# Spectral convolution by cosine transforms, residual normalisation and codebook lookup

A Trainium2 kernel in raw Bass, and a series of changes to it. Each change is traced through the code, then its result is given.

Phase A streams 256 two-channel groups through SBUF, takes truncated cosine transforms on PE with ACT emptying PSUM, and gathers mean and variance on the Vector engine. A middle phase scales the kept modes, multiplies them by the weights on PE and stores the mixed modes to DRAM. Phase B walks the groups again with NT = 16 steps each: PE inverts the transform, adds `x` and scores 64-element rows against codeword pairs. ACT normalises and applies a ReLU, the Vector engine picks the best pair and the codeword inside it, and Pool gathers table rows and adds the codeword to the output. Each engine runs its own program several groups ahead or behind, and explicit semaphore counts order every shared buffer.

## The inputs

The reference program's inputs, by name, type and shape:

~~~text
x: float32 [8, 64, 256, 256]
L0_conv_weights1: float32 [64, 64, 32, 32]
L0_conv_weights2: float32 [64, 64, 32, 32]
L1_conv_embeddings: float32 [64, 1024]
~~~

## The kernel

This version passes the check below.

~~~python
from contextlib import ExitStack
import numpy as np
import concourse.bass as bass
from concourse import mybir
ALU = mybir.AluOpType
ACT = mybir.ActivationFunctionType
AX_X = mybir.AxisListType.X
F32 = mybir.dt.float32
F16 = mybir.dt.float16
I32 = mybir.dt.int32
U32 = mybir.dt.uint32
RMAX = bass.bass_isa.ReduceOp.max
P = 128
B, C, H, W = 8, 64, 256, 256
CG = 2
NG = B * C // CG
U = 8
NI = NG // U
T2 = H // P
MX, MY = 64, 32
HALF = MX // 2 * MY
CH = 128
NCH = HALF // CH
KX = CH // MY
CB = 512 // C
NB = MY // CB
WI = 16
WO = C // WI
D = 64
K = 1024
NP = K // 2
NT = CG * H * W // D // P
ROW = 3 * D + 4
DC = float((2 * (H - 1)) * (2 * (W - 1)))
EPS = 1e-5
E_SCALE = 2.0 ** 14
Y_SCALE = 2.0 ** 7
ONE = 2.0 ** 15
class Group:
    def __init__(self, i, r):
        self.i, self.r = i, r
        self.n = U * i + r
        self.buf8, self.buf4, self.buf2 = r % 8, r % 4, r % 2
    def visit(self, size):
        return U // size * self.i + self.r // size
    def exists(self):
        return not isinstance(self.n, int) or 0 <= self.n < NG
class Pair:
    def __init__(self, i, r):
        self.i, self.r = i, r
        self.n = U // 2 * i + r
        self.buf4, self.buf2 = r % 4, r % 2
    def visit(self, size):
        return U // 2 // size * self.i + self.r // size
    def exists(self):
        return not isinstance(self.n, int) or 0 <= self.n < NG // 2
    def group(self, half):
        return Group(self.i, 2 * self.r + half)
def need(eng, sem, count):
    if not isinstance(count, int) or count > 0:
        eng.wait_ge(sem, count)
def program(nc, x, w1, w2, emb, c_fh, c_fw, c_ih, c_iw, c_id, c_gm, c_rm, out):
    spec = nc.dram_tensor("spec", [B, C, MX * MY], F32, kind="Internal").ap()
    mixed = nc.dram_tensor("mixed", [NG, MX, CG * MY], F32, kind="Internal").ap()
    table = nc.dram_tensor("table", [NP, ROW], F32, kind="Internal").ap()
    x_g = x.rearrange("b (g i) (p t) w -> (b g) p i (t w)", i=CG, t=T2)
    out_g = out.rearrange("b (g i) (p t) w -> (b g) p i (t w)", i=CG, t=T2)
    spec_g = spec.rearrange("b (g i) (x y) -> (b g) x i y", i=CG, y=MY)
    spec_c = spec.rearrange("b c m -> c b m")
    mixed_b = mixed.rearrange("(b g) x f -> b g x f", b=B)
    w_m = [w.rearrange("i o x y -> i o (x y)") for w in (w1, w2)]
    with ExitStack() as ctx:
        def sb(name, shape, dt=F32):
            return ctx.enter_context(nc.sbuf_tensor(name, shape, dt))
        def sem(name):
            return ctx.enter_context(nc.semaphore(name))
        bank = [ctx.enter_context(nc.psum_tensor(f"bank{n}", [P, 512], F32)) for n in range(6)]
        conv = ctx.enter_context(nc.psum_tensor("conv", [P, T2, 512], F32))
        bank += [conv[:, t] for t in range(T2)]
        fh = sb("fh", [P, T2, MX])
        fw = sb("fw", [P, 2, MY])
        ih = sb("ih", [MX, T2 * P])
        iw = sb("iw", [CG * MY, CG * W])
        ident = sb("ident", [P, P])
        gmask = sb("gmask", [P, C // CG])
        rmask = sb("rmask", [P, 3])
        avg = sb("avg", [P, P])
        ones = sb("ones", [D, P])
        mhalf = sb("mhalf", [P, B])
        avg_all = sb("avg_all", [P, P])
        consts = ((fh, c_fh), (fw, c_fw), (ih, c_ih), (iw, c_iw), (ident, c_id), (gmask, c_gm), (rmask, c_rm))
        E = sb("E", [P, NP, 2])
        S = sb("S", [P, 2, NP])
        S2 = sb("S2", [P, 2, NP])
        eh = sb("eh", [P, 2, NP], F16)
        el = sb("el", [P, 2, NP], F16)
        part = sb("part", [P, 2, NP], F16)
        tb = sb("tb", [P, 4, ROW])
        tsq = sb("tsq", [P, 4, 2, D])
        tnorm = sb("tnorm", [P, 4, 2])
        sc = sb("sc", [P, 9])
        amax0, amax, inv_a, inv_s, ymul, ymulh, bscale, escale, ymuln = (sc[:, n:n + 1] for n in range(9))
        X = sb("X", [P, 8, CG * T2 * W])
        st = sb("st", [P, U, 2, 6])
        mvs = sb("mvs", [P, U, 2])
        mv_all = sb("mv_all", [P, NG, 2])
        dev_all = sb("dev_all", [P, NG])
        mean_all = sb("mean_all", [P, NG])
        sel8 = sb("sel8", [P, B, C // CG])
        v_c = sb("v_c", [P, B])
        r_c = sb("r_c", [P, B])
        m_c = sb("m_c", [P, B])
        dc_fix = sb("dc_fix", [C, B])
        Us = sb("Us", [2 * MX, 2, 512])
        UTs = sb("UTs", [P, 2, 512])
        Fs = sb("Fs", [2 * MX, 4, CG * MY])
        arena = sb("arena", [P, 2 * C * CH])
        Wc = arena[:].rearrange("p (v o m) -> p v o m", v=2, o=C)
        taken = [0]
        def from_arena(*dims):
            size = int(np.prod(dims))
            taken[0] += size
            assert taken[0] <= 2 * C * CH
            names = "abc"[:len(dims)]
            return arena[:, taken[0] - size:taken[0]].rearrange(
                f"p ({' '.join(names)}) -> p {' '.join(names)}", **dict(zip(names, dims)))
        Xc = sb("Xc", [P, 2, B, CH])
        Xb = sb("Xb", [P, 2, CH, 2 * B])
        Oc = sb("Oc", [P, 2, C, MY])
        M = sb("M", [MX, 2, CG * MY])
        Ts = sb("Ts", [CG * MY, T2 * P])
        sums = sb("sums", [P, 2])
        squares = sb("squares", [P, CG * T2 * W], F16)
        small = sb("small", [P, 8])
        delta2, ve, rs, rr, rrn, nb = (small[:, n:n + 1] for n in range(6))
        mean1 = sb("mean1", [P, 2])
        YS = sb("YS", [P, NT, 2 * D], F16)
        Y = from_arena(4, NT, D)
        t1 = sb("t1", [P, 2, NT, P], F16)
        t2 = sb("t2", [P, 2, NT, P], F16)
        R = from_arena(4, NP)
        Fm = from_arena(4, NP)
        mx = sb("mx", [P, 4])
        idx = sb("idx", [P, 2, NT, 8], U32)
        q = from_arena(2, NT, ROW)
        prod = from_arena(NT, D)
        dot = sb("dot", [P, NT])
        odd = sb("odd", [P, NT], I32)
        consts_in = sem("consts_in")
        emb_in = sem("emb_in")
        held = {n: sem(f"held_{n}") for n in ("pe", "act", "dve", "pool", "sp")}
        dve_step = sem("dve_step")
        ids_ready = sem("ids_ready")
        amax_in = sem("amax_in")
        amax_all = sem("amax_all")
        esq_in = sem("esq_in")
        esq_done = sem("esq_done")
        tab_tr = sem("tab_tr")
        tab_ready = sem("tab_ready")
        tab_out = sem("tab_out")
        codes_ready = sem("codes_ready")
        xa_in = [sem(f"xa_in{n}") for n in range(U)]
        a_h, a_u, a_tr, a_ut, a_w, a_f = (sem(n) for n in ("a_h", "a_u", "a_tr", "a_ut", "a_w", "a_f"))
        a_bn, a_mv, a_mvc = (sem(n) for n in ("a_bn", "a_mv", "a_mvc"))
        fs_out = [sem(f"fs_out{n}") for n in range(4)]
        s_mean, s_dev, s_var, s_ve, s_rstd = (sem(n) for n in ("s_mean", "s_dev", "s_var", "s_ve", "s_rstd"))
        w_in = [sem(f"w_in{n}") for n in range(2)]
        xs_in = [sem(f"xs_in{n}") for n in range(2)]
        m_x, m_mm, m_ev = (sem(n) for n in ("m_x", "m_mm", "m_ev"))
        o_out = [sem(f"o_out{n}") for n in range(2)]
        x_in = [sem(f"x_in{n}") for n in range(8)]
        m_in = [sem(f"m_in{n}") for n in range(2)]
        y_out = [sem(f"y_out{n}") for n in range(8)]
        gath = [sem(f"gath{n}") for n in range(4)]
        b_inv, b_t, b_conv, b_x1, b_sq, b_st, b_delta2, b_ve, b_rs, b_rr, b_nb = (
            sem("b_" + n) for n in "inv t conv x1 sq st delta2 ve rs rr nb".split())
        b_y, b_yl, b_sc, b_rl, b_ttr, b_mi, b_p, b_red, b_sel, b_pr, b_fin = (
            sem("b_" + n) for n in "y yl sc rl ttr mi p red sel pr fin".split())
        turned = [sem(f"turned{n}") for n in range(2)]
        t2_in = [sem(f"t2_in{n}") for n in range(2)]
        def hold(eng, name, count):
            if not isinstance(count, int):
                eng.sem_inc(held[name], 1)
        block = ctx.enter_context(nc.Block())
        @block.sync
        def _(sp):
            sp.dma_start(E[0:D], emb.rearrange("d (j e) -> d j e", e=2)).then_inc(emb_in, 16)
            sp.dma_start(E[D:P], emb.rearrange("d (j e) -> d j e", e=2)).then_inc(emb_in, 16)
            for tile, src in consts:
                sp.dma_start(tile[:], src).then_inc(consts_in, 16)
            def load_weights(c, v, outs=slice(0, C)):
                for n in range(2):
                    sp.dma_start(Wc[64 * n:64 * n + 64, v, outs],
                                 w_m[n][:, outs, bass.ds(c * CH, CH)]).then_inc(w_in[v], 16)
            def group_a(g):
                if g.r % 2 == 0:
                    need(sp, a_h, Pair(g.i, g.r // 2).n - 3)
                    hold(sp, "sp", g.n)
                need(sp, a_bn, g.n - 7)
                sp.dma_start(X[:, g.buf8].rearrange("p (i f) -> p i f", i=CG), x_g[g.n]).then_inc(xa_in[g.buf8], 16)
            def store_a(p):
                need(sp, a_f, p.n + 1)
                hold(sp, "sp", p.n)
                for half in range(2):
                    sp.dma_start(spec_g[p.group(half).n],
                                 Fs[half * MX:(half + 1) * MX, p.buf4].rearrange("x (i y) -> x i y", i=CG)
                                 ).then_inc(fs_out[p.buf4], 16)
            def body_a(i):
                for r in range(U):
                    group_a(Group(i, r))
                    if r % 2 == 1 and Pair(i, r // 2 - 5).exists():
                        store_a(Pair(i, r // 2 - 5))
            body_a(0)
            body_a(1)
            for v in range(2):
                load_weights(v, v, slice(0, WO))
            with sp.Fori(2, WI + 1) as i:
                body_a(i)
                for v in range(2):
                    load_weights(v, v, bass.ds((i - 1) * WO, WO))
            with sp.Fori(WI + 1, NI) as i:
                body_a(i)
            for r in range(-1, U // 2):
                store_a(Pair(NI - 1, r))
            sp.wait_ge(tab_ready, 1)
            sp.dma_start(table.rearrange("(c p) w -> p c w", p=P), tb[:]).then_inc(tab_out, 16)
            for n in range(4):
                sp.wait_ge(fs_out[n], 32 * NI)
            def load_m(i, v):
                c = 2 * i + v
                need(sp, m_x, c - 1)
                for n in range(2):
                    sp.dma_start(Xc[64 * n:64 * n + 64, v],
                                 spec_c[:, :, bass.ds(c * CH + n * HALF, CH)]).then_inc(xs_in[v], 16)
                if not (isinstance(i, int) and i == 0):
                    need(sp, m_mm, NB * (c - 1))
                    load_weights(c, v)
            load_m(0, 0)
            load_m(0, 1)
            with sp.Fori(1, NCH // 2) as i:
                for v in range(2):
                    load_m(i, v)
            def load_x(g):
                need(sp, y_out[g.buf8], 16 * g.visit(8))
                sp.dma_start(X[:, g.buf8].rearrange("p (i f) -> p i f", i=CG), x_g[g.n]).then_inc(x_in[g.buf8], 16)
            def load_modes(g):
                need(sp, b_inv, g.n - 1)
                sp.dma_start(M[:, g.buf2], mixed[g.n]).then_inc(m_in[g.buf2], 16)
            def store_y(g):
                need(sp, b_fin, g.n + 1)
                sp.dma_start(out_g[g.n], X[:, g.buf8].rearrange("p (i f) -> p i f", i=CG)).then_inc(y_out[g.buf8], 16)
            sp.wait_ge(a_h, NG // 2)
            sp.wait_ge(a_bn, NG)
            for r in range(5):
                load_x(Group(0, r))
            for n in range(2):
                sp.wait_ge(o_out[n], 32 * KX * (NCH // 2))
            for r in range(3):
                load_modes(Group(0, r))
            def turn_y(g):
                need(sp, b_yl, g.n + 1)
                hold(sp, "sp", g.n)
                need(sp, b_sc, NT * (g.n - 1))
                hold(sp, "sp", g.n)
                sp.dma_start_transpose(t1[:, g.buf2], YS[:].rearrange("p k f -> p (k f)")).then_inc(turned[g.buf2], 16)
            def copy_yh(g):
                need(sp, turned[g.buf2], 16 * (g.visit(2) + 1))
                sp.dma_start(t2[0:D, g.buf2], t1[0:D, g.buf2]).then_inc(t2_in[g.buf2], 16)
            load_modes(Group(0, 3))
            turn_y(Group(0, 0))
            copy_yh(Group(0, 0))
            def body(i):
                for r in range(U):
                    if Group(i, r + 5).exists():
                        load_x(Group(i, r + 5))
                    if Group(i, r + 4).exists():
                        load_modes(Group(i, r + 4))
                    if Group(i, r + 1).exists():
                        turn_y(Group(i, r + 1))
                        copy_yh(Group(i, r + 1))
                    if Group(i, r - 1).exists():
                        store_y(Group(i, r - 1))
            body(0)
            with sp.Fori(1, NI - 1) as i:
                body(i)
            body(NI - 1)
            store_y(Group(NI - 1, U - 1))
            for n in range(U):
                sp.wait_ge(y_out[n], 16 * NI)
        @block.tensor
        def _(pe):
            pe.wait_ge(consts_in, 16 * len(consts))
            pe.wait_ge(ids_ready, 1)
            pe.wait_ge(esq_in, 1)
            for e in range(2):
                last = nc.tensor.matmul(bank[e][:], ones[:], S2[0:D, e], start=True, stop=True)
            last.then_inc(esq_done, 1)
            for c in range(4):
                for e in range(2):
                    last = nc.tensor.transpose(bank[2][:, (2 * c + e) * D:(2 * c + e + 1) * D],
                                               E[0:D, c * P:(c + 1) * P, e], ident[0:D, 0:D])
            last.then_inc(tab_tr, 1)
            pe.wait_ge(codes_ready, 1)
            def dct_h(p):
                for half in range(2):
                    g = p.group(half)
                    need(pe, xa_in[g.buf8], 16 * (g.visit(8) + 1))
                need(pe, a_u, p.n - 1)
                for t in range(T2):
                    for half in range(2):
                        xg = X[:, p.group(half).buf8].rearrange("p (i t w) -> p t i w", i=CG, t=T2)
                        last = nc.tensor.matmul(bank[p.buf2][half * MX:(half + 1) * MX], fh[:, t], xg[:, t],
                                                start=t == 0, stop=t == T2 - 1, tile_position=(0, half * MX))
                last.then_inc(a_h, 1)
            def turn(p):
                need(pe, a_u, p.n + 1)
                need(pe, a_ut, p.n - 1)
                for wc in range(2):
                    for i in range(CG):
                        last = nc.tensor.transpose(bank[2 + p.buf2][:, (2 * wc + i) * P:(2 * wc + i + 1) * P],
                                                   Us[:, p.buf2, i * W + wc * P:i * W + (wc + 1) * P], ident[:])
                last.then_inc(a_tr, 1)
            def dct_w(p):
                need(pe, a_ut, p.n + 1)
                need(pe, a_f, p.n - 1)
                for i in range(CG):
                    for wc in range(2):
                        last = nc.tensor.matmul(bank[4 + p.buf2][:, i * MY:(i + 1) * MY],
                                                UTs[:, p.buf2, (2 * wc + i) * P:(2 * wc + i + 1) * P],
                                                fw[:, wc], start=wc == 0, stop=wc == 1)
                last.then_inc(a_w, 1)
            def body_a(i):
                for r in range(U // 2):
                    dct_h(Pair(i, r))
                    if Pair(i, r - 2).exists():
                        dct_w(Pair(i, r - 2))
                    if Pair(i, r - 1).exists():
                        turn(Pair(i, r - 1))
            body_a(0)
            with pe.Fori(1, NI) as i:
                body_a(i)
            dct_w(Pair(NI - 1, U // 2 - 2))
            turn(Pair(NI - 1, U // 2 - 1))
            dct_w(Pair(NI - 1, U // 2 - 1))
            pe.wait_ge(a_mvc, NI)
            nc.tensor.matmul(bank[6][:, 0:NG], avg[:], mv_all[:, :, 0], start=True, stop=True).then_inc(s_mean, 1)
            pe.wait_ge(s_dev, 1)
            nc.tensor.matmul(bank[7][:, 0:NG], avg[:], dev_all[:], start=True, stop=True).then_inc(s_var, 1)
            pe.wait_ge(a_ut, NG // 2)
            pe.wait_ge(a_f, NG // 2)
            def mix(i, v):
                c = 2 * i + v
                need(pe, w_in[v], 32 * (WI + i))
                need(pe, m_x, c + 1)
                for bk in range(NB):
                    need(pe, m_ev, NB * (c - 2) + bk + 1)
                    hold(pe, "pe", i)
                    for j in range(KX):
                        for n in range(CB):
                            m = j * MY + bk * CB + n
                            last = nc.tensor.matmul(bank[NB * v + bk][32 * j:32 * j + 2 * B, n * C:(n + 1) * C],
                                                    Xb[:, v, m], Wc[:, v, :, m], start=True, stop=True,
                                                    tile_position=(0, 32 * j))
                    last.then_inc(m_mm, 1)
            mix(0, 0)
            mix(0, 1)
            with pe.Fori(1, NCH // 2) as i:
                for v in range(2):
                    mix(i, v)
            pe.wait_ge(m_ev, NB * NCH)
            def inverse_h(g):
                need(pe, m_in[g.buf2], 16 * (g.visit(2) + 1))
                need(pe, b_x1, g.n)
                hold(pe, "pe", g.n)
                nc.tensor.matmul(conv[0:CG * MY, 1, 0:T2 * P], M[:, g.buf2], ih[:], start=True,
                                 stop=True).then_inc(b_inv, 1)
            def add_x(g, t):
                if t == 0:
                    need(pe, x_in[g.buf8], 16 * (g.visit(8) + 1))
                    need(pe, b_t, g.n + 1)
                    need(pe, b_ve, g.n)
                    hold(pe, "pe", g.n)
                xg = X[:, g.buf8].rearrange("p (i t w) -> p t i w", i=CG, t=T2)
                nc.tensor.matmul(conv[:, t].rearrange("p (i w) -> p i w", i=CG), ident[:], xg[:, t],
                                 start=True, stop=False)
            def inverse_w(g, t):
                nc.tensor.matmul(conv[:, t], Ts[:, t * P:(t + 1) * P], iw[:],
                                 start=False, stop=True).then_inc(b_conv, 1)
            def statistics(g):
                need(pe, b_sq, g.n + 1)
                nc.tensor.matmul(conv[:, 0, 0:2], avg_all[:], sums[:], start=True, stop=True).then_inc(b_st, 1)
            def scores(g, k):
                n = NT * g.n + k
                if k == 0:
                    need(pe, t2_in[g.buf2], 16 * (g.visit(2) + 1))
                    hold(pe, "pe", g.n)
                need(pe, b_ttr, n - 3)
                need(pe, b_rl, n - 1)
                for rows, tile, codes in ((P, t1, eh), (D + 3, t2, el)):
                    for e in range(2):
                        last = nc.tensor.matmul(bank[4 + k % 2 if e else k % 4][:], tile[0:rows, g.buf2, k],
                                                codes[0:rows, e], start=rows == P, stop=rows != P)
                last.then_inc(b_sc, 1)
            def body_b(i):
                for r in range(U):
                    g, three, four = Group(i, r), Group(i, r + 3), Group(i, r + 4)
                    for k in range(NT):
                        scores(g, k)
                        if three.exists():
                            if k == 1:
                                add_x(three, 0)
                            if k == 2:
                                inverse_w(three, 0)
                            if k == 3:
                                add_x(three, 1)
                            if k == 4:
                                inverse_w(three, 1)
                            if k == 10:
                                statistics(three)
                        if four.exists() and k == 13:
                            inverse_h(four)
            for r in range(3):
                inverse_h(Group(0, r))
                for t in range(T2):
                    add_x(Group(0, r), t)
                    inverse_w(Group(0, r), t)
                statistics(Group(0, r))
            inverse_h(Group(0, 3))
            body_b(0)
            with pe.Fori(1, NI - 1) as i:
                body_b(i)
            body_b(NI - 1)
        @block.scalar
        def _(act):
            def take_u(p):
                need(act, a_h, p.n + 1)
                need(act, a_tr, p.n - 1)
                nc.scalar.copy(Us[:, p.buf2], bank[p.buf2][:]).then_inc(a_u, 1)
            def take_ut(p):
                need(act, a_tr, p.n + 1)
                need(act, a_w, p.n - 1)
                hold(act, "act", p.n)
                nc.scalar.copy(UTs[:, p.buf2], bank[2 + p.buf2][:]).then_inc(a_ut, 1)
            def take_f(p):
                need(act, a_w, p.n + 1)
                need(act, fs_out[p.buf4], 32 * p.visit(4))
                nc.scalar.copy(Fs[:, p.buf4], bank[4 + p.buf2][:, 0:CG * MY]).then_inc(a_f, 1)
            def body_a(i):
                for r in range(U // 2):
                    take_u(Pair(i, r))
                    if Pair(i, r - 2).exists():
                        take_f(Pair(i, r - 2))
                    if Pair(i, r - 1).exists():
                        take_ut(Pair(i, r - 1))
            body_a(0)
            with act.Fori(1, NI) as i:
                body_a(i)
            take_f(Pair(NI - 1, U // 2 - 2))
            take_ut(Pair(NI - 1, U // 2 - 1))
            take_f(Pair(NI - 1, U // 2 - 1))
            def take_mix(i, v):
                c = 2 * i + v
                need(act, o_out[v], 32 * KX * i)
                for bk in range(NB):
                    need(act, m_mm, NB * c + bk + 1)
                    nc.scalar.copy(Oc[:, v, :, CB * bk:CB * (bk + 1)].rearrange("p o m -> p m o"),
                                   bank[NB * v + bk][:].rearrange("p (m o) -> p m o", m=CB)).then_inc(m_ev, 1)
                act.wait_ge(m_ev, NB * (c + 1))
                for n in range(2):
                    for j in range(KX):
                        act.dma_start(mixed_b[:, :, bass.ds(c * KX + j + n * MX // 2, 1)],
                                      Oc[32 * j + n * B:32 * j + (n + 1) * B, v].rearrange(
                                          "b (g i) y -> b g (i y)", i=CG).unsqueeze(2)).then_inc(o_out[v], 16)
            take_mix(0, 0)
            take_mix(0, 1)
            with act.Fori(1, NCH // 2) as i:
                for v in range(2):
                    take_mix(i, v)
            def take_t(g):
                need(act, b_inv, g.n + 1)
                need(act, b_conv, T2 * g.n)
                nc.scalar.copy(Ts[:], conv[0:CG * MY, 1, 0:T2 * P]).then_inc(b_t, 1)
            def take_x(g):
                need(act, b_conv, T2 * (g.n + 1))
                need(act, b_st, g.n)
                hold(act, "act", g.n)
                nc.scalar.activation(X[:, g.buf8].rearrange("p (i t w) -> p t i w", i=CG, t=T2),
                                     conv[:].rearrange("p t (i w) -> p t i w", i=CG), ACT.Identity,
                                     accum_out=sums[:, 0:1]).then_inc(b_x1, 1)
            def square_sum(g):
                need(act, b_x1, g.n + 1)
                nc.scalar.activation(squares[:], X[:, g.buf8], ACT.Square, scale=-1.0,
                                     bias=mean_all[:, bass.ds(g.n, 1)], accum_out=sums[:, 1:2]).then_inc(b_sq, 1)
            def delta2_of(g):
                need(act, b_st, g.n + 1)
                need(act, b_ve, g.n)
                hold(act, "act", g.n)
                nc.scalar.copy(mean1[:, g.buf2:g.buf2 + 1], conv[:, 0, 0:1])
                nc.scalar.activation(delta2, conv[:, 0, 0:1], ACT.Square, scale=-1.0,
                                     bias=mean_all[:, bass.ds(g.n, 1)]).then_inc(b_delta2, 1)
            def scale_of(g):
                need(act, b_rs, g.n + 1)
                need(act, b_y, g.n)
                hold(act, "act", g.n)
                nc.scalar.activation(rr, rs, ACT.Identity, scale=ymul)
                nc.scalar.activation(rrn, rs, ACT.Identity, scale=ymuln).then_inc(b_rr, 1)
            def bias_of(g):
                need(act, b_rr, g.n + 1)
                nc.scalar.activation(nb, mean1[:, g.buf2:g.buf2 + 1], ACT.Identity, scale=rrn).then_inc(b_nb, 1)
            def high_half(g):
                need(act, b_nb, g.n + 1)
                need(act, turned[1 - g.buf2], 16 * Group(g.i, g.r + 1).visit(2))
                hold(act, "act", g.n)
                xg = X[:, g.buf8].rearrange("p (k d) -> p k d", d=D)
                nc.scalar.activation(YS[:, :, 0:D], xg, ACT.Identity, bias=nb, scale=rr)
            def normalise(g):
                need(act, b_p, g.n - 3)
                xg = X[:, g.buf8].rearrange("p (k d) -> p k d", d=D)
                nc.scalar.activation(Y[:, g.buf4], xg, ACT.Identity, bias=nb, scale=rr).then_inc(b_y, 1)
            def relu(g, k):
                n = NT * g.n + k
                need(act, b_sc, n + 1)
                need(act, b_ttr, n - 3)
                nc.scalar.activation(R[:, k % 4], bank[4 + k % 2][:], ACT.Relu).then_inc(b_rl, 1)
            def body_b(i):
                for r in range(U):
                    g, one, two, three = (Group(i, r + n) for n in range(4))
                    for k in range(NT):
                        relu(g, k)
                        if one.exists():
                            if k == 1:
                                high_half(one)
                            if k == 3:
                                normalise(one)
                        if two.exists():
                            if k == 13:
                                scale_of(two)
                            if k == 14:
                                bias_of(two)
                        if three.exists():
                            if k == 0:
                                take_t(three)
                            if k == 6:
                                take_x(three)
                            if k == 8:
                                square_sum(three)
                            if k == 11:
                                delta2_of(three)
            act.wait_ge(codes_ready, 1)
            for r in range(3):
                take_t(Group(0, r))
                take_x(Group(0, r))
                square_sum(Group(0, r))
                delta2_of(Group(0, r))
                if r < 2:
                    scale_of(Group(0, r))
                    bias_of(Group(0, r))
                if r == 0:
                    high_half(Group(0, 0))
                    normalise(Group(0, 0))
            body_b(0)
            with act.Fori(1, NI - 1) as i:
                body_b(i)
            body_b(NI - 1)
        @block.vector
        def _(dve):
            steps = [0]
            def then(ins):
                steps[0] += 1
                ins.then_inc(dve_step, 1)
                dve.wait_ge(dve_step, steps[0])
            V = nc.vector
            for n in range(8):
                V.memset(bank[n][:], 0.0)
            V.memset(avg[:], 1.0 / P)
            V.memset(avg_all[:], 1.0 / (P * CG * T2 * W))
            V.memset(ones[:], 1.0)
            V.memset(mhalf[:], -0.5)
            V.memset(t2[D:P], ONE)
            V.memset(Xb[:], 0.0)
            V.memset(tb[:], 0.0)
            dve.wait_ge(consts_in, 16 * len(consts))
            dve.sem_inc(ids_ready, 1)
            dve.wait_ge(emb_in, 32)
            Ef = E[:].rearrange("p j e -> p (j e)")
            V.tensor_reduce(amax0, Ef, AX_X, ALU.max, apply_absolute_value=True).then_inc(amax_in, 1)
            V.tensor_tensor(S2[:].rearrange("p e j -> p j e"), E[:], E[:], ALU.mult).then_inc(esq_in, 1)
            dve.wait_ge(amax_all, 1)
            then(V.tensor_scalar(amax, amax, 1e-30, None, ALU.max))
            then(V.reciprocal(inv_a, amax))
            then(V.tensor_scalar(inv_s, amax, 1.0 / 16.0, 1.0, ALU.mult, ALU.max))
            then(V.reciprocal(inv_s, inv_s))
            V.tensor_scalar(ymul, inv_s, Y_SCALE, None, ALU.mult)
            V.tensor_scalar(ymuln, inv_s, -Y_SCALE, None, ALU.mult)
            V.tensor_scalar(ymulh, inv_s, Y_SCALE / 2, None, ALU.mult)
            V.tensor_scalar(escale, inv_a, E_SCALE, None, ALU.mult)
            then(V.scalar_tensor_tensor(bscale, inv_a, -Y_SCALE * E_SCALE / 2 / ONE, inv_s, ALU.mult, ALU.mult))
            then(V.tensor_tensor(S[:, 1], E[:, :, 1], E[:, :, 0], ALU.subtract))
            V.tensor_scalar(S[:, 0], E[:, :, 0], escale, None, ALU.mult)
            then(V.tensor_scalar(S[:, 1], S[:, 1], escale, None, ALU.mult))
            then(V.tensor_copy(eh[:], S[:]))
            then(V.tensor_tensor(el[0:D], S[0:D], eh[0:D], ALU.subtract))
            dve.wait_ge(esq_done, 1)
            then(V.tensor_copy(S[:, 0], bank[0][:]))
            then(V.tensor_tensor(S[:, 1], bank[1][:], S[:, 0], ALU.subtract))
            then(V.tensor_scalar(S[:], S[:], bscale, None, ALU.mult))
            for n in range(3):
                then(V.tensor_copy(part[:], S[:]))
                if n == 0:
                    then(V.tensor_scalar(el[D:P], part[D:P], rmask[D:P, 0:1], None, ALU.mult))
                else:
                    then(V.scalar_tensor_tensor(el[D:P], part[D:P], rmask[D:P, n:n + 1], el[D:P], ALU.mult, ALU.add))
                if n < 2:
                    then(V.tensor_tensor(S[:], S[:], part[:], ALU.subtract))
            dve.wait_ge(tab_tr, 1)
            tt = bank[2][:].rearrange("p (c e d) -> p c e d", c=4, e=2)
            V.tensor_copy(tb[:, :, 0:D], tt[:, :, 0])
            then(V.tensor_copy(tb[:, :, D:2 * D], tt[:, :, 1]))
            V.tensor_tensor(tb[:, :, 2 * D:3 * D], tb[:, :, D:2 * D], tb[:, :, 0:D], ALU.subtract)
            te = tb[:, :, 0:2 * D].rearrange("p c (e d) -> p c e d", e=2)
            then(V.tensor_tensor(tsq[:], te, te, ALU.mult))
            then(V.tensor_reduce(tnorm[:], tsq[:], AX_X, ALU.add))
            then(V.tensor_tensor(tnorm[:, :, 0], tnorm[:, :, 1], tnorm[:, :, 0], ALU.subtract))
            then(V.tensor_scalar(tb[:, :, 3 * D], tnorm[:, :, 0], ymulh, None, ALU.mult))
            dve.sem_inc(tab_ready, 1)
            dve.sem_inc(codes_ready, 2)
            def stats(g):
                need(dve, xa_in[g.buf8], 16 * (g.visit(8) + 1))
                for n in range(2):
                    last = V.bn_stats(st[:, g.buf8, n], X[:, g.buf8, 512 * n:512 * (n + 1)])
                last.then_inc(a_bn, 1)
            def join(g):
                need(dve, a_bn, g.n + 1)
                need(dve, a_mvc, g.visit(8))
                hold(dve, "dve", g.n)
                V.bn_aggr(mvs[:, g.buf8], st[:, g.buf8]).then_inc(a_mv, 1)
            def body_a(i):
                for r in range(U // 2):
                    for half in range(2):
                        stats(Pair(i, r).group(half))
                    for half in range(2):
                        join(Pair(i, r).group(half))
                need(dve, a_mv, U * (i + 1))
                V.tensor_copy(mv_all[:, bass.ds(U * i, U), :], mvs[:]).then_inc(a_mvc, 1)
            body_a(0)
            with dve.Fori(1, NI) as i:
                body_a(i)
            dve.wait_ge(s_mean, 1)
            then(V.tensor_copy(mean_all[:], bank[6][:, 0:NG]))
            then(V.tensor_tensor(dev_all[:], mv_all[:, :, 0], mean_all[:], ALU.subtract))
            then(V.tensor_tensor(dev_all[:], dev_all[:], dev_all[:], ALU.mult))
            V.tensor_tensor(dev_all[:], dev_all[:], mv_all[:, :, 1], ALU.add).then_inc(s_dev, 1)
            gm = gmask[:].unsqueeze(1).broadcast_to([P, B, C // CG])
            then(V.tensor_tensor(sel8[:], mean_all[:].rearrange("p (b g) -> p b g", b=B), gm, ALU.mult))
            then(V.tensor_reduce(m_c[:], sel8[:], AX_X, ALU.add))
            dve.wait_ge(s_var, 1)
            then(V.tensor_tensor(sel8[:], bank[7][:, 0:NG].rearrange("p (b g) -> p b g", b=B), gm, ALU.mult))
            then(V.tensor_reduce(v_c[:], sel8[:], AX_X, ALU.add))
            V.tensor_scalar(v_c[:], v_c[:], EPS, None, ALU.add).then_inc(s_ve, 1)
            dve.wait_ge(s_rstd, 1)
            then(V.scalar_tensor_tensor(dc_fix[:], m_c[0:C], DC, r_c[0:C], ALU.mult, ALU.mult))
            def scale(i, v):
                c = 2 * i + v
                need(dve, xs_in[v], 32 * (i + 1))
                need(dve, m_mm, NB * (c - 1))
                for n in range(2):
                    half = slice(64 * n, 64 * n + 64)
                    last = V.tensor_tensor(Xb[half, v, :, n * B:(n + 1) * B],
                                           Xc[half, v].rearrange("p b m -> p m b"),
                                           r_c[half].unsqueeze(1).broadcast_to([64, CH, B]), ALU.mult)
                if isinstance(i, int) and c == 0:
                    then(last)
                    last = V.tensor_tensor(Xb[0:C, v, 0, 0:B], Xb[0:C, v, 0, 0:B], dc_fix[:], ALU.subtract)
                last.then_inc(m_x, 1)
            scale(0, 0)
            scale(0, 1)
            with dve.Fori(1, NCH // 2) as i:
                for v in range(2):
                    scale(i, v)
            def variance_of(g):
                need(dve, b_delta2, g.n + 1)
                need(dve, b_rs, g.n)
                hold(dve, "dve", g.n)
                V.scalar_tensor_tensor(ve, conv[:, 0, 1:2], EPS, delta2, ALU.add, ALU.subtract).then_inc(b_ve, 1)
            def best(g, k):
                n = NT * g.n + k
                need(dve, b_rl, n + 1)
                need(dve, b_mi, n - 3)
                need(dve, b_ttr, n)
                hold(dve, "dve", g.n)
                V.tensor_tensor_reduce(out=Fm[:, k % 4], in0=bank[k % 4][:], in1=R[:, k % 4], scale=1.0,
                                       scalar=-3.0e38, op0=ALU.add, op1=ALU.max,
                                       accum_out=mx[:, k % 4:k % 4 + 1]).then_inc(b_ttr, 1)
            def find(g, k):
                if k == 0:
                    two = Group(g.i, g.r - 2)
                    need(dve, gath[two.buf4], 16 * NT * (two.visit(4) + 1))
                    hold(dve, "dve", g.n)
                V.max_index(idx[:, g.buf2, k], mx[:, k % 4:k % 4 + 1].broadcast_to([P, 8]),
                            Fm[:, k % 4]).then_inc(b_mi, 1)
            def low_half(g):
                need(dve, b_y, g.n + 1)
                hold(dve, "dve", g.n)
                V.tensor_tensor(YS[:, :, D:2 * D], Y[:, g.buf4], YS[:, :, 0:D], ALU.subtract).then_inc(b_yl, 1)
            def products(g):
                need(dve, gath[g.buf4], 16 * NT * (g.visit(4) + 1))
                hold(dve, "dve", g.n)
                V.tensor_tensor(prod[:], q[:, g.buf2, :, 2 * D:3 * D], Y[:, g.buf4], ALU.mult).then_inc(b_p, 1)
            def sum_products(g):
                need(dve, b_p, g.n + 1)
                V.tensor_reduce(dot[:], prod[:], AX_X, ALU.add).then_inc(b_red, 1)
            def choose(g):
                need(dve, b_red, g.n + 1)
                V.tensor_tensor(odd[:], dot[:], q[:, g.buf2, :, 3 * D], ALU.is_gt).then_inc(b_sel, 1)
            def settle(g):
                need(dve, b_sel, g.n + 1)
                hold(dve, "dve", g.n)
                V.copy_predicated(q[:, g.buf2, :, 0:D], odd[:].unsqueeze(2).broadcast_to([P, NT, D]),
                                  q[:, g.buf2, :, D:2 * D]).then_inc(b_pr, 1)
            def small_step(g, k, at):
                before, one, three = (Group(g.i, g.r + n) for n in (-1, 1, 3))
                slot = 2 * k + at
                if before.exists():
                    if slot == 14:
                        products(before)
                    if slot == 16:
                        sum_products(before)
                    if slot == 18:
                        choose(before)
                    if slot == 20:
                        settle(before)
                if one.exists() and slot == 10:
                    low_half(one)
                if three.exists():
                    if slot == 24:
                        variance_of(three)
            def body_b(i):
                for r in range(U):
                    g, before = Group(i, r), Group(i, r - 1)
                    for k in range(NT):
                        best(g, k)
                        small_step(g, k, 0)
                        if k > 0:
                            find(g, k - 1)
                        elif before.exists():
                            find(before, NT - 1)
                        small_step(g, k, 1)
            for r in range(3):
                variance_of(Group(0, r))
                if r == 0:
                    low_half(Group(0, 0))
            body_b(0)
            with dve.Fori(1, NI - 1) as i:
                body_b(i)
            body_b(NI - 1)
            last = Group(NI - 1, U - 1)
            dve.wait_ge(b_ttr, NT * NG)
            find(last, NT - 1)
            products(last)
            sum_products(last)
            choose(last)
            settle(last)
        @block.gpsimd
        def _(pool):
            G = nc.gpsimd
            pool.wait_ge(amax_in, 1)
            G.partition_all_reduce(amax, amax0, P, RMAX).then_inc(amax_all, 1)
            pool.wait_ge(s_ve, 1)
            G.tensor_tensor(r_c[:], v_c[:], mhalf[:], ALU.pow).then_inc(s_rstd, 1)
            def inverse_deviation(g):
                need(pool, b_ve, g.n + 1)
                need(pool, b_rr, g.n)
                G.tensor_tensor(rs, ve, mhalf[:, 0:1], ALU.pow).then_inc(b_rs, 1)
            def gather(g, k):
                need(pool, b_mi, NT * g.n + k + 1)
                if k == 0:
                    need(pool, b_fin, g.n - 1)
                hold(pool, "pool", g.n)
                G.indirect_dma_start(out=q[:, g.buf2, k], out_offset=None, in_=table,
                                     in_offset=bass.IndirectOffsetOnAxis(ap=idx[:, g.buf2, k, 0:1], axis=0)
                                     ).then_inc(gath[g.buf4], 16)
            def finish(g):
                need(pool, b_pr, g.n + 1)
                xg = X[:, g.buf8].rearrange("p (k d) -> p k d", d=D)
                G.tensor_tensor(xg, xg, q[:, g.buf2, :, 0:D], ALU.add).then_inc(b_fin, 1)
            def body_b(i):
                for r in range(U):
                    g, before = Group(i, r), Group(i, r - 1)
                    three = Group(i, r + 3)
                    for k in range(NT):
                        gather(g, k)
                        if before.exists() and k == 10:
                            finish(before)
                        if three.exists() and k == 13:
                            inverse_deviation(three)
            pool.wait_ge(tab_out, 16)
            inverse_deviation(Group(0, 0))
            inverse_deviation(Group(0, 1))
            inverse_deviation(Group(0, 2))
            body_b(0)
            with pool.Fori(1, NI - 1) as i:
                body_b(i)
            body_b(NI - 1)
            finish(Group(NI - 1, U - 1))
def shape_constants():
    def cosines(freq, pos, n, weight_of):
        ends = (weight_of == 0) | (weight_of == n - 1)
        return np.cos(np.pi * np.multiply.outer(pos, freq) / (n - 1)) * np.where(ends, 1.0, 2.0)
    kx = np.concatenate([np.arange(MX // 2), np.arange(H - MX // 2, H)])
    ky = np.arange(MY)
    h, w = np.arange(H), np.arange(W)
    fh = cosines(kx, h, H, h[:, None]).reshape(P, T2, MX)
    fw = cosines(ky, w, W, w[:, None]).reshape(2, P, MY).transpose(1, 0, 2)
    ih = cosines(kx, h, H, kx[None, :]).reshape(P, T2, MX).transpose(2, 1, 0).reshape(MX, T2 * P)
    iw = np.kron(np.eye(CG), cosines(ky, w, W, ky[None, :]).T)
    gm = (np.arange(P)[:, None] % C) // CG == np.arange(C // CG)[None, :]
    rm = np.arange(P)[:, None] == D + np.arange(3)[None, :]
    return [np.ascontiguousarray(a, dtype=np.float32) for a in (fh, fw, ih, iw, np.eye(P), gm, rm)]
def kernel(x, L0_conv_weights1, L0_conv_weights2, L1_conv_embeddings):
    import concourse.bacc as bacc
    from concourse.bass_utils import run_bass_kernel_spmd
    nc = bacc.Bacc("TRN2", target_bir_lowering=False, num_devices=1)
    given = [x, L0_conv_weights1, L0_conv_weights2, L1_conv_embeddings] + shape_constants()
    names = ["x", "w1", "w2", "emb", "c_fh", "c_fw", "c_ih", "c_iw", "c_id", "c_gm", "c_rm"]
    arrays = {n: np.ascontiguousarray(a) for n, a in zip(names, given)}
    args = [nc.dram_tensor(n, a.shape, F32, kind="ExternalInput").ap() for n, a in arrays.items()]
    args.append(nc.dram_tensor("y", (B, C, H, W), F32, kind="ExternalOutput").ap())
    program(nc, *args)
    return run_bass_kernel_spmd(nc, [arrays], core_ids=[0]).results[0]["y"]
~~~

## The check

Each version is built for the chip and then run in the instruction-level simulator with its race detector on. The run must end, and the outputs must be finite and agree with the reference within bounds. A version can fail by a data race (a PSUM bank conflict among them), a semaphore race, a deadlock, NaN or inf, wrong values, a read of memory that it has not written, or a refusal by the build. The simulator fills memory that was never written with NaN and refuses most reads of bytes that still belong to an earlier tile.

## Change 1, to the kernel above

~~~diff
--- before.py
+++ after.py
@@ -31,6 +31,7 @@
 NP = K // 2
 NT = CG * H * W // D // P
 ROW = 3 * D + 4
+TA = 8
 DC = float((2 * (H - 1)) * (2 * (W - 1)))
 EPS = 1e-5
 E_SCALE = 2.0 ** 14
@@ -145,6 +146,7 @@
         q = from_arena(2, NT, ROW)
         prod = from_arena(NT, D)
         dot = sb("dot", [P, NT])
+        summed = sb("summed", [P, 2, D])
         odd = sb("odd", [P, NT], I32)
         consts_in = sem("consts_in")
         emb_in = sem("emb_in")
@@ -174,8 +176,8 @@
         gath = [sem(f"gath{n}") for n in range(4)]
         b_inv, b_t, b_conv, b_x1, b_sq, b_st, b_delta2, b_ve, b_rs, b_rr, b_nb = (
             sem("b_" + n) for n in "inv t conv x1 sq st delta2 ve rs rr nb".split())
-        b_y, b_yl, b_sc, b_rl, b_ttr, b_mi, b_p, b_red, b_sel, b_pr, b_fin = (
-            sem("b_" + n) for n in "y yl sc rl ttr mi p red sel pr fin".split())
+        b_y, b_yl, b_sc, b_rl, b_ttr, b_mi, b_p, b_red, b_dot, b_sel, b_pr, b_fin = (
+            sem("b_" + n) for n in "y yl sc rl ttr mi p red dot sel pr fin".split())
         turned = [sem(f"turned{n}") for n in range(2)]
         t2_in = [sem(f"t2_in{n}") for n in range(2)]
         def hold(eng, name, count):
@@ -517,6 +519,13 @@
                 need(act, b_p, g.n - 3)
                 xg = X[:, g.buf8].rearrange("p (k d) -> p k d", d=D)
                 nc.scalar.activation(Y[:, g.buf4], xg, ACT.Identity, bias=nb, scale=rr).then_inc(b_y, 1)
+            def sum_product(g, k):
+                need(act, b_p, g.n + 1)
+                if k == NT - TA:
+                    need(act, b_sel, g.n)
+                    hold(act, "act", g.n)
+                nc.scalar.activation(summed[:, k % 2], prod[:, k], ACT.Identity,
+                                     accum_out=dot[:, k:k + 1]).then_inc(b_dot, 1)
             def relu(g, k):
                 n = NT * g.n + k
                 need(act, b_sc, n + 1)
@@ -524,9 +533,12 @@
                 nc.scalar.activation(R[:, k % 4], bank[4 + k % 2][:], ACT.Relu).then_inc(b_rl, 1)
             def body_b(i):
                 for r in range(U):
-                    g, one, two, three = (Group(i, r + n) for n in range(4))
+                    g, before, one, two, three = (Group(i, r + n) for n in (0, -1, 1, 2, 3))
                     for k in range(NT):
                         relu(g, k)
+                        if before.exists() and 8 <= k < 8 + TA // 2:
+                            for n in range(2):
+                                sum_product(before, NT - TA + 2 * (k - 8) + n)
                         if one.exists():
                             if k == 1:
                                 high_half(one)
@@ -562,6 +574,8 @@
             with act.Fori(1, NI - 1) as i:
                 body_b(i)
             body_b(NI - 1)
+            for k in range(NT - TA, NT):
+                sum_product(Group(NI - 1, U - 1), k)
         @block.vector
         def _(dve):
             steps = [0]
@@ -704,13 +718,16 @@
                 V.tensor_tensor(YS[:, :, D:2 * D], Y[:, g.buf4], YS[:, :, 0:D], ALU.subtract).then_inc(b_yl, 1)
             def products(g):
                 need(dve, gath[g.buf4], 16 * NT * (g.visit(4) + 1))
+                need(dve, b_dot, TA * g.n)
                 hold(dve, "dve", g.n)
                 V.tensor_tensor(prod[:], q[:, g.buf2, :, 2 * D:3 * D], Y[:, g.buf4], ALU.mult).then_inc(b_p, 1)
             def sum_products(g):
                 need(dve, b_p, g.n + 1)
-                V.tensor_reduce(dot[:], prod[:], AX_X, ALU.add).then_inc(b_red, 1)
+                V.tensor_reduce(dot[:, 0:NT - TA], prod[:, 0:NT - TA], AX_X, ALU.add).then_inc(b_red, 1)
             def choose(g):
                 need(dve, b_red, g.n + 1)
+                need(dve, b_dot, TA * (g.n + 1))
+                hold(dve, "dve", g.n)
                 V.tensor_tensor(odd[:], dot[:], q[:, g.buf2, :, 3 * D], ALU.is_gt).then_inc(b_sel, 1)
             def settle(g):
                 need(dve, b_sel, g.n + 1)
@@ -725,14 +742,14 @@
                         products(before)
                     if slot == 16:
                         sum_products(before)
-                    if slot == 18:
+                    if slot == 24:
                         choose(before)
-                    if slot == 20:
+                    if slot == 25:
                         settle(before)
                 if one.exists() and slot == 10:
                     low_half(one)
                 if three.exists():
-                    if slot == 24:
+                    if slot == 23:
                         variance_of(three)
             def body_b(i):
                 for r in range(U):
@@ -789,7 +806,7 @@
                     three = Group(i, r + 3)
                     for k in range(NT):
                         gather(g, k)
-                        if before.exists() and k == 10:
+                        if before.exists() and k == 12:
                             finish(before)
                         if three.exists() and k == 13:
                             inverse_deviation(three)
~~~

The change moves the last TA of the NT row sums of `prod` from the Vector engine to ACT, writing elementwise results to a new two-slot buffer `summed`, and reschedules `choose`, `settle`, `variance_of` and `finish`. Two things are to be checked: whether successive ACT writes to one slot of `summed` are ordered, and whether `b_dot` reaches every count that `products` and `choose` await.

`sum_product` writes `summed[:, k % 2]`, so rows 8 and 10 share slot 0. ACT issues rows 8 and 9 at `k == 8`, then `square_sum(three)`, `relu(g, 9)` and row 10. The waits up to row 10 are `b_x1`, raised by `take_x` at `k == 6`; `b_sc` at 16 * g.n + 10, whose `scores(g, 9)` waited for `b_rl` at 16 * g.n + 8; `b_ttr` at 16 * g.n + 6, from `best(g, 5)`; and `b_p`, from `products`, which follows `best(g, 7)`.

All of these prove ACT's work only through `relu(g, 7)`; `relu(g, 8)` and row 8 come later. The Trainium skill's page "ScalarE: Activation LUTs" states that back-to-back ACTIVATEs overlap, so issue order alone does not prove that the first write has finished. The two writes to `summed` race, first for Group 0. No printed line reads `summed`, so a chip's outputs would not be harmed.

`b_dot` gains 4 * 2 = 8 for each of Groups 0 to 254 and 8 after the last `body_b`, 2048 in all, which is what `choose` awaits for Group 255. The counts hold; the race remains.

Verdict: it fails with a data race.

Result: the version failed with a data race.

~~~text
RaceCondition: Single-core race (core 0)
WRITE(summed) without proper synchronization with prior op WRITE(summed) which is Activation instruction #543, but this WRITE is only synchronized with Activation instructions through #541.
Prior Instruction I-5167 : ACT Activation wait:S[b_p]>=1 out=[dt.float32@summed_set:[[128, 128], [1, 64]], dt.float32@dot_set+8:[[16, 128], [1, 1]]] in=[dt.float32@arena_set+14976:[[16384, 128], [1, 64]], 0, 1, 0] func=ActivationFunctionType.Identity  update:S[b_dot]++1
Current Instruction I-5176 : ACT Activation wait:S[b_p]>=1 out=[dt.float32@summed_set:[[128, 128], [1, 64]], dt.float32@dot_set+10:[[16, 128], [1, 1]]] in=[dt.float32@arena_set+15104:[[16384, 128], [1, 64]], 0, 1, 0] func=ActivationFunctionType.Identity  update:S[b_dot]++1
~~~

## Change 2, to the kernel above

~~~diff
--- before.py
+++ after.py
@@ -31,6 +31,7 @@
 NP = K // 2
 NT = CG * H * W // D // P
 ROW = 3 * D + 4
+TA = 8
 DC = float((2 * (H - 1)) * (2 * (W - 1)))
 EPS = 1e-5
 E_SCALE = 2.0 ** 14
@@ -174,8 +175,8 @@
         gath = [sem(f"gath{n}") for n in range(4)]
         b_inv, b_t, b_conv, b_x1, b_sq, b_st, b_delta2, b_ve, b_rs, b_rr, b_nb = (
             sem("b_" + n) for n in "inv t conv x1 sq st delta2 ve rs rr nb".split())
-        b_y, b_yl, b_sc, b_rl, b_ttr, b_mi, b_p, b_red, b_sel, b_pr, b_fin = (
-            sem("b_" + n) for n in "y yl sc rl ttr mi p red sel pr fin".split())
+        b_y, b_yl, b_sc, b_rl, b_ttr, b_mi, b_p, b_red, b_dot, b_sel, b_pr, b_fin = (
+            sem("b_" + n) for n in "y yl sc rl ttr mi p red dot sel pr fin".split())
         turned = [sem(f"turned{n}") for n in range(2)]
         t2_in = [sem(f"t2_in{n}") for n in range(2)]
         def hold(eng, name, count):
@@ -407,17 +408,17 @@
                     for k in range(NT):
                         scores(g, k)
                         if three.exists():
-                            if k == 1:
+                            if k == 4:
                                 add_x(three, 0)
-                            if k == 2:
+                            if k == 5:
                                 inverse_w(three, 0)
-                            if k == 3:
+                            if k == 6:
                                 add_x(three, 1)
-                            if k == 4:
+                            if k == 7:
                                 inverse_w(three, 1)
-                            if k == 10:
+                            if k == 14:
                                 statistics(three)
-                        if four.exists() and k == 13:
+                        if four.exists() and k == 15:
                             inverse_h(four)
             for r in range(3):
                 inverse_h(Group(0, r))
@@ -517,6 +518,13 @@
                 need(act, b_p, g.n - 3)
                 xg = X[:, g.buf8].rearrange("p (k d) -> p k d", d=D)
                 nc.scalar.activation(Y[:, g.buf4], xg, ACT.Identity, bias=nb, scale=rr).then_inc(b_y, 1)
+            def sum_product(g, k):
+                need(act, b_p, g.n + 1)
+                if k == NT - TA:
+                    need(act, b_sel, g.n)
+                    hold(act, "act", g.n)
+                nc.scalar.activation(prod[:, k], prod[:, k], ACT.Identity,
+                                     accum_out=dot[:, k:k + 1]).then_inc(b_dot, 1)
             def relu(g, k):
                 n = NT * g.n + k
                 need(act, b_sc, n + 1)
@@ -562,6 +570,8 @@
             with act.Fori(1, NI - 1) as i:
                 body_b(i)
             body_b(NI - 1)
+            for k in range(NT - TA, NT):
+                sum_product(Group(NI - 1, U - 1), k)
         @block.vector
         def _(dve):
             steps = [0]
@@ -704,13 +714,16 @@
                 V.tensor_tensor(YS[:, :, D:2 * D], Y[:, g.buf4], YS[:, :, 0:D], ALU.subtract).then_inc(b_yl, 1)
             def products(g):
                 need(dve, gath[g.buf4], 16 * NT * (g.visit(4) + 1))
+                need(dve, b_dot, TA * g.n)
                 hold(dve, "dve", g.n)
                 V.tensor_tensor(prod[:], q[:, g.buf2, :, 2 * D:3 * D], Y[:, g.buf4], ALU.mult).then_inc(b_p, 1)
             def sum_products(g):
                 need(dve, b_p, g.n + 1)
-                V.tensor_reduce(dot[:], prod[:], AX_X, ALU.add).then_inc(b_red, 1)
+                V.tensor_reduce(dot[:, 0:NT - TA], prod[:, 0:NT - TA], AX_X, ALU.add).then_inc(b_red, 1)
             def choose(g):
                 need(dve, b_red, g.n + 1)
+                need(dve, b_dot, TA * (g.n + 1))
+                hold(dve, "dve", g.n)
                 V.tensor_tensor(odd[:], dot[:], q[:, g.buf2, :, 3 * D], ALU.is_gt).then_inc(b_sel, 1)
             def settle(g):
                 need(dve, b_sel, g.n + 1)
@@ -721,18 +734,18 @@
                 before, one, three = (Group(g.i, g.r + n) for n in (-1, 1, 3))
                 slot = 2 * k + at
                 if before.exists():
+                    if slot == 12:
+                        products(before)
                     if slot == 14:
-                        products(before)
-                    if slot == 16:
                         sum_products(before)
-                    if slot == 18:
+                    if slot == 29:
                         choose(before)
-                    if slot == 20:
+                    if slot == 30:
                         settle(before)
-                if one.exists() and slot == 10:
+                if one.exists() and slot == 7:
                     low_half(one)
                 if three.exists():
-                    if slot == 24:
+                    if slot == 31:
                         variance_of(three)
             def body_b(i):
                 for r in range(U):
@@ -789,9 +802,9 @@
                     three = Group(i, r + 3)
                     for k in range(NT):
                         gather(g, k)
-                        if before.exists() and k == 10:
+                        if before.exists() and k == 14:
                             finish(before)
-                        if three.exists() and k == 13:
+                        if three.exists() and k == 15:
                             inverse_deviation(three)
             pool.wait_ge(tab_out, 16)
             inverse_deviation(Group(0, 0))
~~~

The change splits the row sums of `prod` between `sum_products` and a new ACT function `sum_product`, counted by `b_dot`, and shifts many phase-B steps to other slots. Two things are to be checked: whether ACT issues `sum_product` for each group before `choose` and `products` need its `b_dot` count, and whether the moved `statistics`, `variance_of` and `inverse_deviation` wait only on work that can finish.

`choose(g)` waits for `b_dot` at 8 * (g.n + 1), and `products(g)` at 8 * g.n. The only calls of `sum_product` stand after ACT's `body_b(NI - 1)` and serve Group 255. `choose` for Group 0, in pass r = 1 at slot 29, therefore asks for 8 increments that ACT has not reached. That is a fault, but pass r = 0 has no existing `before`, and r = 0 stops first.

In r = 0, `three` is Group 3. At `k == 11` ACT issues `relu(g, 11)`, the twelfth increment of `b_rl`, and then `delta2_of(three)`, which waits for `b_st` at 4. The opening loop over three groups supplied 3. The fourth comes from `statistics(three)`, now at `k == 14` on PE, behind `scores(g, 14)`. With n = 14, `need(pe, b_rl, n - 1)` asks for 13. The thirteenth is `relu(g, 12)`, which ACT issues behind `delta2_of(three)`.

ACT waits for PE's `b_st`, and PE waits for ACT's `b_rl`. `variance_of` needs `b_delta2` from that same `delta2_of`, and `inverse_deviation` needs `b_ve`, so both stay behind the circle.

Verdict: it deadlocks.

Result: the version deadlocked.

~~~text
DeadlockException: Deadlock detected!
simulate(): machine quiescent with 17 timeline(s) still parked — deadlock:
  Core 0: ACT waits for PE, PE waits for ACT.
  The program has branches, so an instruction said to be still to come may never run.
  Core 0: ACT is stuck at I-5108 (EventSemaphore, just before kernel.py:499): b_st (Sem179) is 3 and must be >= 4. PE I-1874 (Matmult, kernel.py:392) would add 1, but comes 4 instructions after I-1869, where PE is stuck; 20 more instructions would add to it.
  Core 0: PE is stuck at I-1869 (Matmult, kernel.py:402): b_rl (Sem188) is 12 and must be >= 13. ACT I-5113 (Activation, kernel.py:532) would add 1, but comes 4 instructions after I-5108, where ACT is stuck; 371 more instructions would add to it.
[cut]
~~~

## Change 3, to the kernel above

~~~diff
--- before.py
+++ after.py
@@ -31,6 +31,7 @@
 NP = K // 2
 NT = CG * H * W // D // P
 ROW = 3 * D + 4
+TA = 8
 DC = float((2 * (H - 1)) * (2 * (W - 1)))
 EPS = 1e-5
 E_SCALE = 2.0 ** 14
@@ -174,8 +175,8 @@
         gath = [sem(f"gath{n}") for n in range(4)]
         b_inv, b_t, b_conv, b_x1, b_sq, b_st, b_delta2, b_ve, b_rs, b_rr, b_nb = (
             sem("b_" + n) for n in "inv t conv x1 sq st delta2 ve rs rr nb".split())
-        b_y, b_yl, b_sc, b_rl, b_ttr, b_mi, b_p, b_red, b_sel, b_pr, b_fin = (
-            sem("b_" + n) for n in "y yl sc rl ttr mi p red sel pr fin".split())
+        b_y, b_yl, b_sc, b_rl, b_ttr, b_mi, b_p, b_red, b_dot, b_sel, b_pr, b_fin = (
+            sem("b_" + n) for n in "y yl sc rl ttr mi p red dot sel pr fin".split())
         turned = [sem(f"turned{n}") for n in range(2)]
         t2_in = [sem(f"t2_in{n}") for n in range(2)]
         def hold(eng, name, count):
@@ -517,6 +518,13 @@
                 need(act, b_p, g.n - 3)
                 xg = X[:, g.buf8].rearrange("p (k d) -> p k d", d=D)
                 nc.scalar.activation(Y[:, g.buf4], xg, ACT.Identity, bias=nb, scale=rr).then_inc(b_y, 1)
+            def sum_product(g, k):
+                need(act, b_p, g.n + 1)
+                if k == NT - TA:
+                    need(act, b_sel, g.n)
+                    hold(act, "act", g.n)
+                nc.scalar.activation(prod[:, k], prod[:, k], ACT.Identity,
+                                     accum_out=dot[:, k:k + 1]).then_inc(b_dot, 1)
             def relu(g, k):
                 n = NT * g.n + k
                 need(act, b_sc, n + 1)
@@ -562,6 +570,8 @@
             with act.Fori(1, NI - 1) as i:
                 body_b(i)
             body_b(NI - 1)
+            for k in range(NT - TA, NT):
+                sum_product(Group(NI - 1, U - 1), k)
         @block.vector
         def _(dve):
             steps = [0]
@@ -704,13 +714,16 @@
                 V.tensor_tensor(YS[:, :, D:2 * D], Y[:, g.buf4], YS[:, :, 0:D], ALU.subtract).then_inc(b_yl, 1)
             def products(g):
                 need(dve, gath[g.buf4], 16 * NT * (g.visit(4) + 1))
+                need(dve, b_dot, TA * g.n)
                 hold(dve, "dve", g.n)
                 V.tensor_tensor(prod[:], q[:, g.buf2, :, 2 * D:3 * D], Y[:, g.buf4], ALU.mult).then_inc(b_p, 1)
             def sum_products(g):
                 need(dve, b_p, g.n + 1)
-                V.tensor_reduce(dot[:], prod[:], AX_X, ALU.add).then_inc(b_red, 1)
+                V.tensor_reduce(dot[:, 0:NT - TA], prod[:, 0:NT - TA], AX_X, ALU.add).then_inc(b_red, 1)
             def choose(g):
                 need(dve, b_red, g.n + 1)
+                need(dve, b_dot, TA * (g.n + 1))
+                hold(dve, "dve", g.n)
                 V.tensor_tensor(odd[:], dot[:], q[:, g.buf2, :, 3 * D], ALU.is_gt).then_inc(b_sel, 1)
             def settle(g):
                 need(dve, b_sel, g.n + 1)
@@ -725,14 +738,14 @@
                         products(before)
                     if slot == 16:
                         sum_products(before)
-                    if slot == 18:
+                    if slot == 24:
                         choose(before)
-                    if slot == 20:
+                    if slot == 25:
                         settle(before)
                 if one.exists() and slot == 10:
                     low_half(one)
                 if three.exists():
-                    if slot == 24:
+                    if slot == 23:
                         variance_of(three)
             def body_b(i):
                 for r in range(U):
@@ -789,7 +802,7 @@
                     three = Group(i, r + 3)
                     for k in range(NT):
                         gather(g, k)
-                        if before.exists() and k == 10:
+                        if before.exists() and k == 12:
                             finish(before)
                         if three.exists() and k == 13:
                             inverse_deviation(three)
~~~

The change gives the last TA row sums of `prod` to a new in-place ACT function `sum_product`, counted by `b_dot`, and moves `choose`, `settle`, `variance_of` and `finish` to other slots. Two things are to be checked: whether in-place writes to `prod` stay clear of what `sum_products` reads, and whether `sum_product` calls supply the `b_dot` counts that `products` and `choose` await for every group.

`sum_products` reads `prod[:, 0:NT - TA]`, rows 0 to 7. `sum_product` reads and writes `prod[:, k]` for k from 8 to 15, behind `need(act, b_p, g.n + 1)`. The rows are disjoint, and both follow `products`, so the in-place writes are clear of the reduction.

`choose` asks for 8 * (g.n + 1) increments of `b_dot`. ACT's `body_b` contains no call of `sum_product`; the only eight calls follow `body_b(NI - 1)` and serve Group 255. In r = 0 `before` does not exist. In r = 1, slot 24, after `best(g, 12)`, the Vector engine enters `choose` for Group 0 and waits for 8 with `b_dot` at 0. It has then raised `b_ttr` to 16 + 13 = 29.

PE's `scores` for Group 2, k = 1, has n = 33 and needs `b_ttr` at 30, which is `best(g, 13)` of Group 1, behind `choose`. ACT's `relu` for n = 33 needs `b_sc` at 34, while PE has given 33. ACT's closing loop lies far behind that `relu`. The Vector engine waits for ACT, ACT for PE, and PE for the Vector engine.

Verdict: it deadlocks.

Result: the version deadlocked.

~~~text
DeadlockException: Deadlock detected!
simulate(): machine quiescent with 8 timeline(s) still parked — deadlock:
  Core 0: DVE waits for ACT, ACT waits for PE, PE waits for DVE.
  The program has branches, so an instruction said to be still to come may never run.
  Core 0: DVE is stuck at I-7620 (TensorTensor, kernel.py:727): b_dot (Sem193) is 0 and must be >= 8. ACT I-7164 (Activation, kernel.py:526) would add 1, but comes 1159 instructions after I-5206, where ACT is stuck; 7 more instructions would add to it.
  Core 0: ACT is stuck at I-5206 (EventSemaphore, just before kernel.py:532): b_sc (Sem187) is 33 and must be >= 34. PE I-2005 (Matmult, kernel.py:402) would add 1, but comes 4 instructions after I-2001, where PE is stuck; 350 more instructions would add to it.
[cut]
~~~

## Change 4, to the kernel above

~~~diff
--- before.py
+++ after.py
@@ -31,6 +31,7 @@
 NP = K // 2
 NT = CG * H * W // D // P
 ROW = 3 * D + 4
+TA = 8
 DC = float((2 * (H - 1)) * (2 * (W - 1)))
 EPS = 1e-5
 E_SCALE = 2.0 ** 14
@@ -174,8 +175,8 @@
         gath = [sem(f"gath{n}") for n in range(4)]
         b_inv, b_t, b_conv, b_x1, b_sq, b_st, b_delta2, b_ve, b_rs, b_rr, b_nb = (
             sem("b_" + n) for n in "inv t conv x1 sq st delta2 ve rs rr nb".split())
-        b_y, b_yl, b_sc, b_rl, b_ttr, b_mi, b_p, b_red, b_sel, b_pr, b_fin = (
-            sem("b_" + n) for n in "y yl sc rl ttr mi p red sel pr fin".split())
+        b_y, b_yl, b_sc, b_rl, b_ttr, b_mi, b_p, b_red, b_dot, b_sel, b_pr, b_fin = (
+            sem("b_" + n) for n in "y yl sc rl ttr mi p red dot sel pr fin".split())
         turned = [sem(f"turned{n}") for n in range(2)]
         t2_in = [sem(f"t2_in{n}") for n in range(2)]
         def hold(eng, name, count):
@@ -517,6 +518,13 @@
                 need(act, b_p, g.n - 3)
                 xg = X[:, g.buf8].rearrange("p (k d) -> p k d", d=D)
                 nc.scalar.activation(Y[:, g.buf4], xg, ACT.Identity, bias=nb, scale=rr).then_inc(b_y, 1)
+            def sum_product(g, k):
+                need(act, b_p, g.n + 1)
+                if k == NT - TA:
+                    need(act, b_sel, g.n)
+                    hold(act, "act", g.n)
+                nc.scalar.activation(prod[:, k], prod[:, k], ACT.Identity,
+                                     accum_out=dot[:, k:k + 1]).then_inc(b_dot, 1)
             def relu(g, k):
                 n = NT * g.n + k
                 need(act, b_sc, n + 1)
@@ -725,9 +733,9 @@
                         products(before)
                     if slot == 16:
                         sum_products(before)
-                    if slot == 18:
+                    if slot == 24:
                         choose(before)
-                    if slot == 20:
+                    if slot == 25:
                         settle(before)
                 if one.exists() and slot == 10:
                     low_half(one)
~~~

The change defines an ACT function `sum_product` and semaphore `b_dot`, leaves the full reduction in `sum_products`, and moves `choose` and `settle` to slots 24 and 25. Two things are to be checked: whether Pool's wait on `b_pr` in `finish` at `k == 10` holds back no gather that the Vector engine needs before `settle`, and whether `variance_of`, now behind `choose` in slot 24, still gets its inputs.

Pool issues `gather(g, 0)` to `gather(g, 10)` and then `finish(before)`, which waits for `b_pr` from `settle(before)`, now slot 25, k = 12. Gathers 11 to 15 of g stand behind it. Up to slot 25 the Vector engine waits on `gath` twice: `find(g, 0)` for Group g.n - 2 and `products(before)` for `before`. Pool issued both sets in earlier passes. The blocked gathers are first awaited by `products(g)` in the next pass. SP's `store_y` also waits on `finish`, but the `copy_yh` for g and the `load_modes` for g.n + 4 stand ahead of it.

At slot 24, `choose(before)` needs `b_red`, raised by `sum_products` at slot 16, so it blocks nothing. `variance_of(three)` then needs `b_delta2` at three.n + 1. ACT issues `delta2_of(three)` at `k == 11`, ahead of the `relu(g, 12)` that `best(g, 12)` has already awaited. Its `b_rs` count, three.n, comes from Pool's previous pass, or for Group 3 from Pool's opening calls. PE overwrites `conv[:, 0]` only after `add_x` sees `b_ve`, so the variance is intact.

`sum_product` is never called, no line waits on `b_dot`, and `sum_products` still fills all 16 columns of `dot`.

Verdict: it passes the check.

Result: the version passed the check.

## Change 5, on top of change 4

~~~diff
--- before.py
+++ after.py
@@ -532,9 +532,12 @@
                 nc.scalar.activation(R[:, k % 4], bank[4 + k % 2][:], ACT.Relu).then_inc(b_rl, 1)
             def body_b(i):
                 for r in range(U):
-                    g, one, two, three = (Group(i, r + n) for n in range(4))
+                    g, before, one, two, three = (Group(i, r + n) for n in (0, -1, 1, 2, 3))
                     for k in range(NT):
                         relu(g, k)
+                        if before.exists() and 8 <= k < 8 + TA // 2:
+                            for n in range(2):
+                                sum_product(before, NT - TA + 2 * (k - 8) + n)
                         if one.exists():
                             if k == 1:
                                 high_half(one)
@@ -570,6 +573,8 @@
             with act.Fori(1, NI - 1) as i:
                 body_b(i)
             body_b(NI - 1)
+            for k in range(NT - TA, NT):
+                sum_product(Group(NI - 1, U - 1), k)
         @block.vector
         def _(dve):
             steps = [0]
@@ -712,13 +717,16 @@
                 V.tensor_tensor(YS[:, :, D:2 * D], Y[:, g.buf4], YS[:, :, 0:D], ALU.subtract).then_inc(b_yl, 1)
             def products(g):
                 need(dve, gath[g.buf4], 16 * NT * (g.visit(4) + 1))
+                need(dve, b_dot, TA * g.n)
                 hold(dve, "dve", g.n)
                 V.tensor_tensor(prod[:], q[:, g.buf2, :, 2 * D:3 * D], Y[:, g.buf4], ALU.mult).then_inc(b_p, 1)
             def sum_products(g):
                 need(dve, b_p, g.n + 1)
-                V.tensor_reduce(dot[:], prod[:], AX_X, ALU.add).then_inc(b_red, 1)
+                V.tensor_reduce(dot[:, 0:NT - TA], prod[:, 0:NT - TA], AX_X, ALU.add).then_inc(b_red, 1)
             def choose(g):
                 need(dve, b_red, g.n + 1)
+                need(dve, b_dot, TA * (g.n + 1))
+                hold(dve, "dve", g.n)
                 V.tensor_tensor(odd[:], dot[:], q[:, g.buf2, :, 3 * D], ALU.is_gt).then_inc(b_sel, 1)
             def settle(g):
                 need(dve, b_sel, g.n + 1)
~~~

The change calls `sum_product` on ACT for each group, narrows `sum_products` to the first NT - TA rows, and adds `b_dot` waits to `products` and `choose`. Two things are to be checked: whether ACT can reach all TA calls for a group while the Vector engine waits in `choose`, and whether accesses to `prod` and `dot` by the two engines are ordered or disjoint.

ACT issues two calls of `sum_product(before, ...)` at each of k = 8 to 11, covering rows 8 to 15. They need `b_p` from `products(before)` at slot 14, k = 7, and `b_sel` from the preceding group's `choose`. `relu(g, 11)` needs `b_ttr` at 16 * g.n + 8, which is `best(g, 7)`. The Vector engine enters `choose(before)` after `best(g, 12)`, which waited for `relu(g, 12)`; that `relu` stands behind all eight calls on ACT. Groups 0 to 254 give 2040 increments and the closing loop gives 8, so `choose(last)` receives its 2048. `products(last)` needs only 2040.

`products` writes all of `prod` after `b_dot` reaches 8 * g.n, when ACT has finished the previous group's rows. Then `sum_products` reads rows 0 to 7 and ACT touches rows 8 to 15, each call its own row.

`sum_products` writes `dot` columns 0 to 7 and ACT writes 8 to 15. `choose` reads all 16 after both `b_red` and `b_dot`. ACT's next writes wait at k == 8 for `b_sel`, and the next `sum_products` follows `settle`, which also waited for `b_sel`. Every conflicting access is ordered.

Verdict: it passes the check.

Result: the version passed the check.

## Change 6, on top of change 5

~~~diff
--- before.py
+++ after.py
@@ -573,8 +573,6 @@
             with act.Fori(1, NI - 1) as i:
                 body_b(i)
             body_b(NI - 1)
-            for k in range(NT - TA, NT):
-                sum_product(Group(NI - 1, U - 1), k)
         @block.vector
         def _(dve):
             steps = [0]
@@ -748,7 +746,7 @@
                 if one.exists() and slot == 10:
                     low_half(one)
                 if three.exists():
-                    if slot == 24:
+                    if slot == 23:
                         variance_of(three)
             def body_b(i):
                 for r in range(U):
@@ -805,7 +803,7 @@
                     three = Group(i, r + 3)
                     for k in range(NT):
                         gather(g, k)
-                        if before.exists() and k == 10:
+                        if before.exists() and k == 12:
                             finish(before)
                         if three.exists() and k == 13:
                             inverse_deviation(three)
~~~

The change removes the `sum_product` loop that followed ACT's final `body_b`, moves `variance_of` to slot 23 and moves Pool's `finish` to `k == 12`. Two things are to be checked: whether `variance_of` at slot 23 waits only on a `b_delta2` count that ACT can supply by then, and whether `b_dot` reaches the count that the closing `choose(last)` awaits.

`variance_of(three)` at slot 23, k = 11, waits for `b_delta2` at three.n + 1. ACT issues `delta2_of(three)` at `k == 11`, behind `relu(g, 11)` and the calls of `sum_product`. That `relu` needs `b_ttr` at 16 * g.n + 8, already passed, and the calls need `b_p` from slot 14. `statistics(three)` follows `scores(g, 10)` on PE and needs `b_sq` from `k == 8`. Its other wait, `b_rs` at three.n, is met by Pool's previous pass or opening calls. None of this lies behind slot 23, so both waits end.

ACT's only calls of `sum_product` are now inside `body_b`, for `before`. The pass for g = 0 has none, because `before` is -1. Passes 1 to 255 serve Groups 0 to 254, so `b_dot` ends at 255 * 8 = 2040. Nothing on ACT serves Group 255.

After the last `body_b`, `products(last)` asks for 8 * 255 = 2040 and proceeds, then `choose(last)` asks for 8 * 256 = 2048. No remaining instruction adds to `b_dot`, so the Vector engine stops there. `settle(last)` never raises `b_pr` to 256, Pool's `finish(Group(NI - 1, U - 1))` never raises `b_fin` to 256, and SP's last `store_y` never starts.

Verdict: it deadlocks.

Result: the version deadlocked.

~~~text
DeadlockException: Deadlock detected!
simulate(): machine quiescent with 8 timeline(s) still parked — deadlock:
  The program has branches, so an instruction said to be still to come may never run.
  Core 0: DVE is stuck at I-10689 (TensorTensor, kernel.py:728): b_dot (Sem193) is 2040 and must be >= 2048. Everything found on this core that adds to it has run; ACT I-7547 (Activation, kernel.py:526) is the last in program order.
  Core 0: SP is stuck at I-964 (DMACopy, kernel.py:252): b_fin (Sem196) is 255 and must be >= 256. PL I-12808 (TensorTensor, kernel.py:799) would add 1, but PL is stuck at it.
[cut]
~~~
